# A change to a kernel

A Trainium2 kernel in raw Bass. Each change is traced through the code before it is run; then its result is given, and at the end why.

## The inputs

From the reference program:

~~~python
kernel_name = 'mk_flamingo_gated_d1_seqx_r4_d77ec5'
~~~

The reference program's inputs, by name, type and shape:

~~~text
x: float32 [4, 512, 512]
itok_BxS_13_99985: int32 [4, 512]
ctx_2048: float32 [4, 512, 512]
g_xattn: float32 [1]
g_ffn: float32 [1]
L0_ffn_w_gate: float32 [2048, 512]
L0_ffn_w_up: float32 [2048, 512]
L0_ffn_w_down: float32 [512, 2048]
~~~

## The kernel

This version passes the check below. Parts that the changes do not touch are left out, as marked.

~~~python
from contextlib import ExitStack
import concourse.bass as bass
from concourse import mybir
F32 = mybir.dt.float32
F32R = mybir.dt.float32r
BF16 = mybir.dt.bfloat16
I32 = mybir.dt.int32
ALU = mybir.AluOpType
ACT = mybir.ActivationFunctionType
AX_X = mybir.AxisListType.X
P = 128
T = 2048
D = 512
F = 2048
E = 4
NT = T // P
DC = D // P
FC = F // P
NQ = F // 512
VOCAB = 25000
PER_EXPERT = VOCAB // E
NI = NT + E - 1
N_LEAD = NT - 3
LN_EPS = 1e-5
Q_EPS = 1e-5
QB = 128.0
MAGIC = 12582912.0
HAD_SCALE = float(F) ** -0.5
C_ID, C_H, C_TRI, C_ONE, C_IOTA = 0, P, 2 * P, 3 * P, 4 * P
C_TOK, C_ROW = 5 * P, 5 * P + NT
C_PART, C_N = 5 * P + 2 * NT, 5 * P + 2 * NT + 4
def ds(i, n=1):
    return bass.ds(i, n)
class Steps:
    def __init__(self, eng, sem, base=0):
        self.eng, self.sem, self.base, self.n = eng, sem, base, 0
    def did(self, ins):
        ins.then_inc(self.sem, 1)
        self.n += 1
    def wait(self):
        self.eng.wait_ge(self.sem, self.base + self.n)
def gated_moe_bitnet_kernel(nc, x, ids, ctxt, wgate, wup, wdown, gates, consts, out):
    with ExitStack() as persistent:
        def sb(name, shape, dt, stack=persistent):
            return stack.enter_context(nc.sbuf_tensor(name, shape, dt))
        def sem(name):
            return persistent.enter_context(nc.semaphore(name))
        cst = sb("cst", [P, C_N], F32)
        ident = cst[:, C_ID:C_ID + P]
        had = cst[:, C_H:C_H + P]
        ident_bf = sb("ident_bf", [P, P], BF16)
        xs = sb("xs", [P, NT, D], F32)
        wq = sb("wq", [P, 3, DC * F], BF16)
        order = sb("order", [P, NT], I32)
        gate_in = sb("gate_in", [P, 2], F32)
        tanh_g = sb("tanh_g", [P, 2], F32)
        wabs = sb("wabs", [P, 4], F32)
        wsum = sb("wsum", [P, 3], F32)
        wmean = sb("wmean", [P, 3], F32)
        wscale = sb("wscale", [P, 3], F32)
        gate_c = sb("gate_c", [P, 1], F32)
        up_c = sb("up_c", [P, 1], F32)
        down_c = sb("down_c", [P, 1], F32)
        spacer = sb("spacer", [P, 1], F32)
        neg_half = sb("neg_half", [P, 1], F32)
        item_stats = sb("item_stats", [P, 2, 6], F32)
        item_mv = sb("item_mv", [P, 2, 2], F32)
        item_var = sb("item_var", [P, 2], F32)
        item_rstd = sb("item_rstd", [P, 2], F32)
        ffn_stats = sb("ffn_stats", [P, 2, 6], F32)
# ... lines 71 to 76 stand in the diff
        xqs = sb("xqs", [P, 2], F32)
# ... lines 78 to 93 stand in the diff
        member = sb("member", [P, E, NT], F32, early)
        total = sb("total", [P, E * NT], F32, early)
        incl = sb("incl", [P, E * NT], F32, early)
        excl = sb("excl", [P, E * NT], F32, early)
        place = sb("place", [P, E, NT], F32, early)
        pos = sb("pos", [P, NT], F32, early)
        pos_i = sb("pos_i", [P, NT], I32, early)
        hi_i = sb("hi_i", [P, NT], I32, early)
        lo_i = sb("lo_i", [P, NT], I32, early)
# ... lines 103 to 108 stand in the diff
        cut = sb("cut", [P, E], F32, early)
        cut_row = sb("cut_row", [P, E], F32, early)
        cut_place = sb("cut_place", [P, E], F32, early)
        tile_e = sb("tile_e", [P, NT], F32, early)
# ... lines 113 to 121 stand in the diff
        xq = sb("xq", [P, 2, D], BF16, late)
        xqT = sb("xqT", [P, 2, DC, P], BF16, late)
        sg = sb("sg", [P, 2, 512], F32, late)
        prod = sb("prod", [P, 2, FC, P], F32, late)
        bfly = sb("bfly", [P, FC, P], F32, late)
        mixed = sb("mixed", [P, 2, FC, P], F32, late)
        mT = sb("mT", [P, 2, 4, P], F32, late)
        y = sb("y", [P, 2, F], F32, late)
        yq = sb("yq", [P, 2, F], BF16, late)
# ... lines 131 to 136 left out
        res = sb("res", [P, 2, D], F32, late)
        late.close()
        bank = [persistent.enter_context(nc.psum_tensor(f"bank{b}", [P, 512], F32)) for b in range(8)]
        ps_xT, ps_h, ps_aT, ps_y, ps_rank, ps_order, ps_wsum = (bank[b] for b in (0, 1, 2, 3, 4, 5, 6))
        ps_gate, ps_up, ps_mT, ps_had, ps_yT, ps_down, ps_xqT = bank[0], (bank[1], bank[2]), *bank[3:8]
        yT_bf = ps_yT[:, :].bitcast(BF16).rearrange("p (b m) -> p b m", m=P)
        xqT_bf = ps_xqT[:, 0:D // 2].bitcast(BF16).rearrange("p (b m) -> p b m", m=P)
        in_small = sem("in_small")
        in_slot = [sem(f"in_slot{c}") for c in range(4)]
        gathered = [sem(f"gathered{t}") for t in range(4)]
        dve_step, pool_step, act_step = sem("dve_step"), sem("pool_step"), sem("act_step")
        member_set, rank_done, picks_set, order_done, order_set = map(
            sem, ("member_set", "rank_done", "picks_set", "order_done", "order_set"))
        tables_set, tanh_done, id_bf_set = sem("tables_set"), sem("tanh_done"), sem("id_bf_set")
        ct_hi_set, ct_lo_set = sem("ct_hi_set"), sem("ct_lo_set")
        stats_set, rstd_set, xn_set = sem("stats_set"), sem("rstd_set"), sem("xn_set")
        xT_done, xT_hi_set, xT_lo_set = sem("xT_done"), sem("xT_hi_set"), sem("xT_lo_set")
        h_done, sil_set, act_set = sem("h_done"), sem("sil_set"), sem("act_set")
        aT_done, aT_hi_set, aT_lo_set = sem("aT_done"), sem("aT_hi_set"), sem("aT_lo_set")
        y_done, item_done = sem("y_done"), sem("item_done")
# ... lines 157 to 162 stand in the diff
        had_done, y_set = sem("had_done"), sem("y_set")
        yqs_set, yround_set, yq_set = sem("yqs_set"), sem("yround_set"), sem("yq_set")
        yT_done, yqT_set, down_done, res_set = sem("yT_done"), sem("yqT_set"), sem("down_done"), sem("res_set")
        stored = [sem("stored0"), sem("stored1")]
        res_free = sem("res_free")
# ... lines 168 to 170 left out
        def _(sp):
            sp.dma_start(idt[:, :], ids).then_inc(in_small, 16)
            sp.dma_start(cst[:, :], consts).then_inc(in_small, 16)
            sp.dma_start(gate_in[:, :], gates).then_inc(in_small, 16)
            for e in range(E):
                sp.dma_start(stage[:, e, :], ctxt[:, e, :]).then_inc(in_slot[e], 16)
            for w in range(3):
                for c in range(4):
                    if w == 0:
                        sp.wait_ge(ct_lo_set, c + 1)
                    else:
                        sp.wait_ge(wq_set, 4 * (w - 1) + c + 1)
                    sp.dma_start(stage[:, c, :], W_DRAM[w][:, c, :]).then_inc(in_slot[c], 16)
        @block.gpsimd
        def _(pool):
            nc.gpsimd.memset(neg_half[:, :], -0.5).then_inc(pool_step, 1)
# ... lines 187 to 217 stand in the diff
                    pool.indirect_dma_start(out=out, in_=res[:, r % 2, :], in_offset=None,
                                            out_offset=bass.IndirectOffsetOnAxis(ap=order[:, r:r + 1], axis=0),
                                            bounds_check=T - 1).then_inc(stored[r % 2], 16)
                    if r >= 1:
                        pool.wait_ge(stored[(r - 1) % 2], 16 * ((r - 1) // 2 + 1))
                        pool.nop().then_inc(res_free, 1)
            pool.wait_ge(stored[0], 16 * (NT // 2))
            pool.wait_ge(stored[1], 16 * (NT // 2))
        @block.tensor
        def _(pe):
            def f32_transposes(bank_, src, done):
                for c in range(4):
                    last = nc.tensor.transpose(bank_[:, c * P:(c + 1) * P], src(c), ident)
                last.then_inc(done, 1)
            pe.wait_ge(in_small, 48)
            pe.wait_ge(member_set, 1)
            m = member[:, :, :].rearrange("p e t -> p (e t)")
            nc.tensor.matmul(ps_rank[:, 0:64], cst[:, C_TRI:C_TRI + P], m, start=True, stop=True)
            nc.tensor.matmul(ps_order[:, 64:128], cst[:, C_ONE:C_ONE + P], m, start=True,
# ... lines 237 to 243 stand in the diff
                return pe.value_load(exp_tab[0:1, ds(k)], min_val=0, max_val=E - 1)
            def product(bank_, lhs_hi, lhs_lo, e, done):
                last = None
                for c in range(DC):
                    cols = slice(c * P, (c + 1) * P)
                    for n, (l, r) in enumerate(((lhs_hi, ct_hi), (lhs_hi, ct_lo), (lhs_lo, ct_hi))):
                        last = nc.tensor.matmul(bank_[:, :], l[:, cols], r[:, ds(e * DC + c), :],
                                                start=(c == 0 and n == 0), stop=(c == DC - 1 and n == 2))
                last.then_inc(done, 1)
            def x_transposes(k, b):
                pe.wait_ge(xn_set, k + 1)
                f32_transposes(ps_xT, lambda c: xn[:, b, c * P:(c + 1) * P], xT_done)
            def up_product(k, b, first=False):
                e = expert_of(k)
                pe.wait_ge(xT_hi_set, k + 1)
# ... lines 259 to 265 stand in the diff
            def down_product(k):
                e = expert_of(k)
                pe.wait_ge(aT_hi_set, k + 1)
                pe.wait_ge(aT_lo_set, k + 1)
                product(ps_y, aT_hi[:, :], aT_lo[:, :], e, y_done)
            x_transposes(0, 0)
            pe.wait_ge(ct_hi_set, E)
            pe.wait_ge(ct_lo_set, E)
            pe.wait_ge(tables_set, 1)
            up_product(0, 0, first=True)
            x_transposes(1, 1)
            a_transposes(0)
# ... lines 278 to 288 stand in the diff
            down_product(NI - 1)
            def x_int_transposes(t, b):
                pe.wait_ge(xq_set, t + 1)
                for c in range(DC):
                    last = nc.tensor.transpose(xqT_bf[:, c, :], xq[:, b, c * P:(c + 1) * P], ident_bf[:, :])
                last.then_inc(xqT_done, 1)
            def body(t, b, gu=True, had_=True, down=True, xt=True):
                for n in range(NQ):
# ... lines 297 to 300 left out
                    if gu:
                        if n == 0:
                            pe.wait_ge(xqT_set, t + 1)
                        q = t * NQ + n
                        if not (isinstance(q, int) and q == 0):
                            pe.wait_ge(sg_set, q)
                        for c in range(DC):
                            last = nc.tensor.matmul(ps_gate[:, :], xqT[:, b, c, :],
                                                    wq[:, 0, c * F + 512 * n:c * F + 512 * (n + 1)],
                                                    start=(c == 0), stop=(c == DC - 1))
                        last.then_inc(gate_done, 1)
                        if not (isinstance(q, int) and q < 2):
                            pe.wait_ge(prod_set, q - 1)
                        for c in range(DC):
                            last = nc.tensor.matmul(ps_up[n % 2][:, :], xqT[:, b, c, :],
                                                    wq[:, 1, c * F + 512 * n:c * F + 512 * (n + 1)],
                                                    start=(c == 0), stop=(c == DC - 1))
                        last.then_inc(up_done, 1)
                    if down and n >= 2:
                        h = n - 2
                        pe.wait_ge(yq_set, (t - 3) * 2 + h + 1)
                        for g in range(8):
                            last = nc.tensor.transpose(yT_bf[:, g, :], yq[:, 1 - b, (8 * h + g) * P:(8 * h + g + 1) * P],
                                                       ident_bf[:, :])
                        last.then_inc(yT_done, 1)
                    if xt and n == 3:
                        x_int_transposes(t + 1, 1 - b)
                    if had_:
                        q = (t - 2) * NQ + n
                        pe.wait_ge(mT_set, q + 1)
                        if not (isinstance(q, int) and q == 0):
                            pe.wait_ge(y_set, q)
                        for c in range(4):
                            last = nc.tensor.matmul(ps_had[:, c * P:(c + 1) * P], mT[:, n % 2, c, :], had,
                                                    start=True, stop=True)
                        last.then_inc(had_done, 1)
# ... lines 337 to 354 stand in the diff
            for t in range(NT - 2, NT + 3):
                body(t, t % 2, gu=t < NT, had_=t < NT + 2, xt=t < NT - 1)
        @block.scalar
# ... lines 358 to 370 stand in the diff
            def a_upper(k):
                act_e.wait_ge(aT_done, k + 1)
                nc.scalar.activation(aT_hi[:, :], ps_aT[:, :], ACT.Copy).then_inc(aT_hi_set, 1)
            def weight_abs(w, c):
                act_e.wait_ge(in_slot[c], w * 16 + 32)
                nc.scalar.activation(wq[:, 2, c * F:(c + 1) * F], stage[:, c, :], ACT.Abs,
                                     accum_out=wabs[:, c:c + 1]).then_inc(wabs_set, 1)
            def weight_round(w, c):
                act_e.wait_ge(wclip_set, w * 4 + (c + 1))
                act_e.wait_ge(ct_hi_set, E)
                nc.scalar.activation(wq[:, ds(w), c * F:(c + 1) * F].rearrange("p a n -> p (a n)"), stage[:, c, :], ACT.Copy,
                                     bias=-MAGIC).then_inc(wq_set, 1)
            x_upper(0, 0)
            silu_h(0)
            x_upper(1, 1)
            a_upper(0)
# ... lines 387 to 399 stand in the diff
                act_e.wait_ge(xqT_done, t + 1)
                nc.scalar.activation(xqT[:, b, :, :], xqT_bf[:, :, :], ACT.Copy).then_inc(xqT_set, 1)
            def body(t, b, gu=True, had_=True, rnd=True, xt=True):
                for n in range(NQ):
                    if had_:
                        q = (t - 2) * NQ + n
                        act_e.wait_ge(mT_done, q + 1)
                        if not (isinstance(q, int) and q < 2):
                            act_e.wait_ge(had_done, q - 1)
                        nc.scalar.activation(mT[:, n % 2, :, :].rearrange("p c m -> p (c m)"), ps_mT[:, :],
                                             ACT.Copy).then_inc(mT_set, 1)
                    if gu:
                        q = t * NQ + n
# ... lines 413 to 418 stand in the diff
                        h = n - 2
                        act_e.wait_ge(yT_done, (t - 3) * 2 + h + 1)
                        if not (isinstance(t, int) and t == 3):
                            act_e.wait_ge(down_done, (t - 4) * 2 + h + 1)
                        nc.scalar.activation(yqT[:, h, :, :], yT_bf[:, :, :], ACT.Copy).then_inc(yqT_set, 1)
                    if xt and n == 3:
                        x_int_evacuate(t + 1, 1 - b)
                    if had_:
                        q = (t - 2) * NQ + n
                        act_e.wait_ge(had_done, q + 1)
# ... lines 429 to 443 stand in the diff
            for t in range(NT - 2, NT + 3):
                body(t, t % 2, gu=t < NT, had_=t < NT + 2, xt=t < NT - 1)
        @block.vector
        def _(dve):
            tt, ts, stt = nc.vector.tensor_tensor, nc.vector.tensor_scalar, nc.vector.scalar_tensor_tensor
            st = Steps(dve, dve_step)
            dve.wait_ge(in_small, 48)
            for e in range(1, E):
                st.did(ts(member[:, e, :], idt[:, :], float(PER_EXPERT * e), None, ALU.is_ge))
            nc.vector.tensor_copy(ident_bf[:, :], ident).then_inc(id_bf_set, 1)
            st.did(nc.vector.memset(incl[:, :], 1.0))
            st.wait()
            st.did(ts(member[:, 0, :], member[:, 1, :], -1.0, 1.0, ALU.mult, ALU.add))
            for e in range(1, E - 1):
                last = tt(member[:, e, :], member[:, e, :], member[:, e + 1, :], ALU.subtract)
            last.then_inc(member_set, 1)
            def ct_lower(e):
                dve.wait_ge(ct_hi_set, e + 1)
                hi = ct_hi[:, e * DC:(e + 1) * DC, :].rearrange("p c n -> p (c n)")
                lo = ct_lo[:, e * DC:(e + 1) * DC, :].rearrange("p c n -> p (c n)")
                tt(lo, stage[:, e, :], hi.bitcast(F32), ALU.subtract).then_inc(ct_lo_set, 1)
            dve.wait_ge(rank_done, 1)
            st.did(nc.vector.tensor_copy(total[:, :], ps_order[:, 64:128]))
            st.wait()
            st.did(nc.vector.tensor_tensor_scan(excl[:, :], incl[:, :], total[:, :], 0.0, ALU.mult, ALU.add))
            st.wait()
            st.did(tt(excl[:, :], excl[:, :], total[:, :], ALU.subtract))
            st.wait()
            pl = place[:, :, :].rearrange("p e t -> p (e t)")
            st.did(tt(pl, ps_rank[:, 0:64], excl[:, :], ALU.add))
            st.wait()
            st.did(tt(pl, pl, member[:, :, :].rearrange("p e t -> p (e t)"), ALU.mult))
            st.wait()
            st.did(nc.vector.tensor_reduce(pos[:, :], place[:, :, :].rearrange("p e t -> p t e"), AX_X, ALU.add))
            st.wait()
            st.did(nc.vector.tensor_copy(pos_i[:, :], pos[:, :]))
            st.wait()
            st.did(ts(hi_i[:, :], pos_i[:, :], 7, None, ALU.logical_shift_right))
            st.did(ts(lo_i[:, :], pos_i[:, :], P - 1, None, ALU.bitwise_and))
            st.wait()
            st.did(nc.vector.tensor_copy(hi_f[:, :], hi_i[:, :]))
            st.did(nc.vector.tensor_copy(lo_f[:, :], lo_i[:, :]))
            st.wait()
            st.did(tt(pick_tile[:, :, :], cst[:, C_IOTA:C_IOTA + NT].unsqueeze(1).to_broadcast([P, NT, NT]),
                      hi_f[:, :].unsqueeze(2).to_broadcast([P, NT, NT]), ALU.is_equal))
# ... lines 489 to 499 stand in the diff
            firsts = excl[:, :].rearrange("p (e t) -> p e t", e=E)[:, :, 0]
            st.did(nc.vector.tensor_copy(start[:, 0:E], firsts))
            st.did(nc.vector.memset(start[:, E:E + 1], float(T)))
            st.did(nc.vector.tensor_copy(start_i[:, :], firsts))
            st.wait()
            st.did(ts(cut_i[:, :], start_i[:, :], 7, None, ALU.logical_shift_right))
            st.did(ts(tile_e[:, :], row0, start[:, 1:2], None, ALU.is_ge))
            st.did(ts(place_e[:, :], places, start[:, 1:2], None, ALU.is_ge))
            for e in range(2, E):
                st.wait()
                st.did(stt(tile_e[:, :], row0, start[:, e:e + 1], tile_e[:, :], ALU.is_ge, ALU.add))
                st.did(stt(place_e[:, :], places, start[:, e:e + 1], place_e[:, :], ALU.is_ge, ALU.add))
            st.wait()
            st.did(tt(base_mask[:, :], place_e[:, :], tile_e[:, :], ALU.is_equal))
            st.did(ts(cut[:, :], cut_i[:, :], float(NT - 1), None, ALU.min))
            st.wait()
            st.did(ts(cut_row[:, :], cut[:, :], float(P), None, ALU.mult))
            st.wait()
            st.did(ts(cut_place[:, :], cut_row[:, :], part, None, ALU.add))
            st.wait()
            st.did(tt(cut_mask[:, :, 0], cut_place[:, 1:E], start[:, 1:E], ALU.is_ge))
            st.did(tt(cut_mask[:, :, 1], cut_place[:, 1:E], start[:, 2:E + 1], ALU.is_lt))
            st.did(tt(cut_mask[:, :, 2], cut_row[:, 1:E], start[:, 1:E], ALU.not_equal))
            st.wait()
            st.did(tt(cut_mask[:, :, 3], cut_mask[:, :, 0], cut_mask[:, :, 1], ALU.mult))
            st.wait()
            st.did(tt(cut_mask[:, :, 3], cut_mask[:, :, 3], cut_mask[:, :, 2], ALU.mult))
            st.wait()
            dve.wait_ge(tanh_done, 1)
            g = tanh_g[:, 0:1]
            L, X = N_LEAD, N_LEAD + E - 1
            st.did(ts(weight[:, 0:L], base_mask[:, 0:L], g, None, ALU.mult))
            st.did(ts(weight[:, L:X], cut_mask[:, :, 3], g, None, ALU.mult))
            st.did(ts(weight[:, X:NI], base_mask[:, L:NT], g, None, ALU.mult))
            nc_copy = nc.vector.tensor_copy
            st.did(nc_copy(exp_tab[:, 0:L], tile_e[:, 0:L]))
            st.did(nc_copy(exp_tab[:, L:X], cst[:, C_IOTA + 1:C_IOTA + E]))
            st.did(nc_copy(exp_tab[:, X:NI], tile_e[:, L:NT]))
# ... lines 538 to 544 stand in the diff
            def rows(tau):
                return xs[:, ds(tau), :].rearrange("p a n -> p (a n)")
            def stats(k, b, s):
                tau = tile_of(k)
                s.did(nc.vector.bn_stats(item_stats[:, b, :], rows(tau)))
                s.wait()
                nc.vector.memset(spacer[:, :], 0.0)
                nc.vector.bn_aggr(item_mv[:, b, :], item_stats[:, b, :]).then_inc(stats_set, 1)
            def normalise(k, b):
                tau = tile_of(k)
                dve.wait_ge(rstd_set, k + 1)
                dve.wait_ge(stats_set, k + 1)
                ts(xn[:, b, :], rows(tau), item_mv[:, b, 0:1], item_rstd[:, b:b + 1], ALU.subtract,
# ... lines 558 to 564 stand in the diff
            def a_lower(k):
                dve.wait_ge(aT_hi_set, k + 1)
                tt(aT_lo[:, :], ps_aT[:, :], aT_hi[:, :].bitcast(F32), ALU.subtract).then_inc(aT_lo_set, 1)
            def update(k):
                tau = tile_of(k)
# ... lines 570 to 589 stand in the diff
                for i in range(6):
# ... lines 591 to 599 stand in the diff
                        s.wait()
                        s.did(ts(wmean[:, ds(w)], wsum[:, ds(w)], 1.0 / (D * F), Q_EPS, ALU.mult, ALU.max))
# ... lines 602 to 652 stand in the diff
                s.wait()
                s.did(nc.vector.reciprocal(yrec[:, b:b + 1], yamax[:, b:b + 1]))
# ... lines 655 to 664 stand in the diff
                tt(prod[:, b, 4 * n:4 * n + 4, :].rearrange("p c m -> p (c m)"), ps_up[n % 2][:, :],
                   sg[:, n % 2, :], ALU.mult).then_inc(prod_set, 1)
            def butterfly(t, b, n, s):
                src = (prod[:, b, :, :], bfly[:, :, :], prod[:, b, :, :], bfly[:, :, :])[n]
                dst = (bfly[:, :, :], prod[:, b, :, :], bfly[:, :, :], mixed[:, b, :, :])[n]
                src, dst = (a.rearrange("p (g two h) m -> p g two (h m)", two=2, h=2 ** n) for a in (src, dst))
                s.wait()
                if n == 3 and not (isinstance(t, int) and t < 2):
                    dve.wait_ge(mT_done, (t - 2) * NQ + NQ)
                s.did(tt(dst[:, :, 0], src[:, :, 0], src[:, :, 1], ALU.add))
                last = tt(dst[:, :, 1], src[:, :, 0], src[:, :, 1], ALU.subtract)
                if n == 3:
                    last.then_inc(mixed_set, 1)
                else:
                    s.did(last)
            def finish(t, b):
                dve.wait_ge(down_done, t * 2 + 2)
                dve.wait_ge(res_free, t + 1)
                stt(res[:, b, :], ps_down[:, :], out_s[:, ds(t)], rows(t), ALU.mult, ALU.add).then_inc(res_set, 1)
            def body(t, b, s, gu=True, bf=True, rnd=True, fin=True, ln=True):
                o = 1 - b
                for n in range(NQ):
                    if ln and n == 0:
                        ln_stats(t + 1, o, s)
                    if rnd and n == 0:
                        y_scale(t - 3, o, s)
                    if gu:
                        multiply(t, b, n)
                    if fin and n == 1:
                        finish(t - 4, b)
                    if bf:
# ... lines 696 to 715 stand in the diff
                    body(t + b, b, s)
                    assert s.n == per, s.n
            st.n += (NT - 6) * per
            for t in range(NT - 2, NT + 4):
# ... lines 720 to 762 left out
~~~

## The check

Each version is built for the chip and then run in the instruction-level simulator with its race detector on. The run must end, and the outputs must be finite and agree with the reference within bounds. A version can fail by a data race, a semaphore race, a deadlock, NaN or inf, wrong values, a read of memory that it has not written, or a refusal by the build. The simulator fills memory that was never written with NaN and refuses most reads of bytes that still belong to an earlier tile.

## Change 1, to the kernel above

~~~diff
--- before.py
+++ after.py
@@ -71,6 +71,10 @@
         ffn_mv = sb("ffn_mv", [P, 2, 2], F32)
         ffn_var = sb("ffn_var", [P, 2], F32)
         ffn_rstd = sb("ffn_rstd", [P, 2], F32)
+        ffn_shift = sb("ffn_shift", [P, 2], F32)
+        relu_top = sb("relu_top", [P, 1], F32)
+        minus_127 = sb("minus_127", [P, P], BF16)
+        down_sum = sb("down_sum", [P, D], BF16)
         xmax = sb("xmax", [P, 2], F32)
         xamax = sb("xamax", [P, 2], F32)
         xrec = sb("xrec", [P, 2], F32)
@@ -78,16 +82,16 @@
         gate_s = sb("gate_s", [P, 2], F32)
         up_s = sb("up_s", [P, NT], F32)
         early = ExitStack()
+        stage = sb("stage", [P, 4, 4 * D], F32, early)
         ct_hi = sb("ct_hi", [P, E * DC, D], F32R, early)
         ct_lo = sb("ct_lo", [P, E * DC, D], F32R, early)
-        stage = sb("stage", [P, 4, 4 * D], F32, early)
         scratch = sb("scratch", [P, 4, D], F32, early)
-        pick_row = scratch[:, :, :].rearrange("p a (t r) -> p (a t) r", r=P)
+        pick_row = scratch[:, 0:2, :].bitcast(BF16).rearrange("p a (t r) -> p (a t) r", r=P)
         xn = scratch[:, 0:2, :]
         sil = scratch[:, 2, :]
         act = scratch[:, 3, :]
-        xT_hi = sb("xT_hi", [P, 2, D], F32R, early)
-        xT_lo = sb("xT_lo", [P, 2, D], F32R, early)
+        xT_hi = sb("xT_hi", [P, D], F32R, early)
+        xT_lo = sb("xT_lo", [P, D], F32R, early)
         aT_hi = sb("aT_hi", [P, D], F32R, early)
         aT_lo = sb("aT_lo", [P, D], F32R, early)
         idt = sb("idt", [P, NT], I32, early)
@@ -103,6 +107,8 @@
         hi_f = sb("hi_f", [P, NT], F32, early)
         lo_f = sb("lo_f", [P, NT], F32, early)
         pick_tile = sb("pick_tile", [P, NT, NT], F32, early)
+        pick_part = sb("pick_part", [P, NT, 2, NT], BF16, early)
+        order_part = sb("order_part", [P, 2, NT], F32, early)
         start = sb("start", [P, E + 1], F32, early)
         start_i = sb("start_i", [P, E], I32, early)
         cut_i = sb("cut_i", [P, E], I32, early)
@@ -113,9 +119,9 @@
         place_e = sb("place_e", [P, NT], F32, early)
         base_mask = sb("base_mask", [P, NT], F32, early)
         cut_mask = sb("cut_mask", [P, 3, 4], F32, early)
-        weight = sb("weight", [P, NI + 1], F32, early)
-        tile_tab = sb("tile_tab", [P, NI + 1], I32, early)
-        exp_tab = sb("exp_tab", [P, NI + 1], I32, early)
+        weight = sb("weight", [P, NI + 2], F32, early)
+        tile_tab = sb("tile_tab", [P, NI + 2], I32, early)
+        exp_tab = sb("exp_tab", [P, NI + 2], I32, early)
         early.close()
         late = ExitStack()
         xn2 = sb("xn2", [P, 2, D], F32, late)
@@ -157,6 +163,9 @@
         wabs_set, wsum_done = sem("wabs_set"), sem("wsum_done")
         wclip_set, wq_set = sem("wclip_set"), sem("wq_set")
         fstats_set, frstd_set, xq_set = sem("fstats_set"), sem("frstd_set"), sem("xq_set")
+        xamax_set, factors_set, xn2_set, xqs_set, xround_set = map(
+            sem, ("xamax_set", "factors_set", "xn2_set", "xqs_set", "xround_set"))
+        down_sum_done, down_sum_set, top_set = sem("down_sum_done"), sem("down_sum_set"), sem("top_set")
         xqT_done, xqT_set = sem("xqT_done"), sem("xqT_set")
         gate_done, up_done, sg_set, prod_set = sem("gate_done"), sem("up_done"), sem("sg_set"), sem("prod_set")
         mixed_set, mT_done, mT_set = sem("mixed_set"), sem("mT_done"), sem("mT_set")
@@ -187,31 +196,55 @@
             nc.gpsimd.nop().then_inc(res_free, 1)
             nc.gpsimd.nop().then_inc(res_free, 1)
             pool.wait_ge(order_set, 1)
-            for t in range(NT):
+            n = 1
+            def gather(t):
                 pool.indirect_dma_start(out=xs[:, t, :], out_offset=None, in_=x,
                                         in_offset=bass.IndirectOffsetOnAxis(ap=order[:, t:t + 1], axis=0),
                                         bounds_check=T - 1).then_inc(gathered[min(t, 3)], 16)
-            pool.wait_ge(pool_step, 1)
-            n = 1
-            for k in range(NI + 1):
+            def item_scale(k, n):
                 b = k % 2
                 pool.wait_ge(stats_set, k + 1)
-                nc.gpsimd.tensor_scalar(item_var[:, b:b + 1], item_mv[:, b, 1:2], LN_EPS, 1.0, ALU.add,
-                                        ALU.mult).then_inc(pool_step, 1)
-                n += 1
-                pool.wait_ge(pool_step, n)
+                nc.gpsimd.tensor_scalar(item_var[:, b:b + 1], item_mv[:, b, 1:2], 1.0, LN_EPS, ALU.mult,
+                                        ALU.add).then_inc(pool_step, 1)
+                pool.wait_ge(pool_step, n + 1)
                 nc.gpsimd.tensor_tensor(item_rstd[:, b:b + 1], item_var[:, b:b + 1], neg_half[:, :],
                                         ALU.pow).then_inc(rstd_set, 1)
+                return n + 1
+            for t in range(4):
+                gather(t)
+            n = item_scale(0, n)
+            gather(4)
+            n = item_scale(1, n)
+            for t in range(5, NT):
+                gather(t)
+            for k in range(2, NI + 2):
+                n = item_scale(k, n)
+            def ffn_scale(t, n):
+                b = t % 2
+                pool.wait_ge(fstats_set, t + 1)
+                nc.gpsimd.tensor_scalar(ffn_var[:, b:b + 1], ffn_mv[:, b, 1:2], 1.0, LN_EPS, ALU.mult,
+                                        ALU.add).then_inc(pool_step, 1)
+                pool.wait_ge(pool_step, n + 1)
+                nc.gpsimd.tensor_tensor(ffn_rstd[:, b:b + 1], ffn_var[:, b:b + 1], neg_half[:, :],
+                                        ALU.pow).then_inc(pool_step, 1)
+                pool.wait_ge(pool_step, n + 2)
+                nc.gpsimd.tensor_scalar(ffn_shift[:, b:b + 1], ffn_mv[:, b, 0:1], ffn_rstd[:, b:b + 1], -1.0,
+                                        ALU.mult, ALU.mult).then_inc(frstd_set, 1)
+                return n + 2
+            def ffn_factors(t):
+                b = t % 2
+                pool.wait_ge(xamax_set, t + 1)
+                if t >= 2:
+                    pool.wait_ge(sg_set, NQ * (t - 1))
+                nc.gpsimd.tensor_scalar(gate_s[:, b:b + 1], xamax[:, b:b + 1], gate_c[:, :], 1.0, ALU.mult, ALU.mult)
+                nc.gpsimd.tensor_scalar(up_s[:, t:t + 1], xamax[:, b:b + 1], up_c[:, :], 1.0, ALU.mult,
+                                        ALU.mult).then_inc(factors_set, 1)
+            n = ffn_scale(0, n)
+            ffn_factors(0)
             for t in range(NT + 4):
-                if t < NT:
-                    b = t % 2
-                    pool.wait_ge(fstats_set, t + 1)
-                    nc.gpsimd.tensor_scalar(ffn_var[:, b:b + 1], ffn_mv[:, b, 1:2], LN_EPS, 1.0, ALU.add,
-                                            ALU.mult).then_inc(pool_step, 1)
-                    n += 1
-                    pool.wait_ge(pool_step, n)
-                    nc.gpsimd.tensor_tensor(ffn_rstd[:, b:b + 1], ffn_var[:, b:b + 1], neg_half[:, :],
-                                            ALU.pow).then_inc(frstd_set, 1)
+                if t + 1 < NT:
+                    n = ffn_scale(t + 1, n)
+                    ffn_factors(t + 1)
                 if t >= 4:
                     r = t - 4
                     pool.wait_ge(res_set, r + 1)
@@ -237,7 +270,8 @@
                              stop=True).then_inc(rank_done, 1)
             pe.wait_ge(picks_set, 1)
             for t in range(NT):
-                last = nc.tensor.matmul(ps_wsum[:, 0:NT], pick_row[:, t, :], pick_tile[:, t, :],
+                last = nc.tensor.matmul(ps_wsum[:, 0:2 * NT], pick_row[:, t, :],
+                                        pick_part[:, t, :, :].rearrange("p a t -> p (a t)"),
                                         start=(t == 0), stop=(t == NT - 1))
             last.then_inc(order_done, 1)
             def expert_of(k):
@@ -259,7 +293,7 @@
                 pe.wait_ge(xT_lo_set, k + 1)
                 if not first:
                     pe.wait_ge(act_set, k)
-                product(ps_h, xT_hi[:, b, :], xT_lo[:, b, :], e, h_done)
+                product(ps_h, xT_hi[:, :], xT_lo[:, :], e, h_done)
             def a_transposes(k):
                 pe.wait_ge(act_set, k + 1)
                 f32_transposes(ps_aT, lambda c: act[:, c * P:(c + 1) * P], aT_done)
@@ -278,11 +312,11 @@
             with pe.Fori(0, 3) as w:
                 for i in range(6):
                     k = w * 6 + (i + 1)
+                    up_product(k, (i + 1) % 2)
                     if i == 2:
                         pe.wait_ge(wabs_set, w * 4 + 4)
                         nc.tensor.matmul(ps_wsum[:, 0:4], cst[:, C_ONE:C_ONE + P],
                                          wabs[:, :], start=True, stop=True).then_inc(wsum_done, 1)
-                    up_product(k, (i + 1) % 2)
                     x_transposes(k + 1, i % 2)
                     down_product(k - 1)
                     a_transposes(k)
@@ -337,18 +371,27 @@
                     if down and n >= 2:
                         h = n - 2
                         pe.wait_ge(yqT_set, (t - 3) * 2 + h + 1)
-                        if h == 0 and not (isinstance(t, int) and t == 3):
-                            pe.wait_ge(res_set, t - 3)
+                        if h == 0:
+                            if not (isinstance(t, int) and t == 3):
+                                pe.wait_ge(res_set, t - 3)
+                            nc.tensor.matmul(ps_down[:, :], minus_127[:, :], down_sum[:, :], start=True, stop=False)
                         for g in range(8):
                             last = nc.tensor.matmul(ps_down[:, :], yqT[:, h, g, :],
                                                     wq[:, 2, (8 * h + g) * D:(8 * h + g + 1) * D],
-                                                    start=(h == 0 and g == 0), stop=(h == 1 and g == 7))
+                                                    start=False, stop=(h == 1 and g == 7))
                         last.then_inc(down_done, 1)
             pe.wait_ge(id_bf_set, 1)
             x_int_transposes(0, 0)
             pe.wait_ge(wq_set, 12)
             for t in range(4):
                 body(t, t % 2, had_=t >= 2, down=t >= 3)
+                if t == 0:
+                    for g in range(FC):
+                        last = nc.tensor.matmul(ps_down[:, :], ident_bf[:, :], wq[:, 2, g * D:(g + 1) * D],
+                                                start=(g == 0), stop=(g == FC - 1))
+                    last.then_inc(down_sum_done, 1)
+                    pe.wait_ge(down_sum_set, 1)
+                    pe.wait_ge(top_set, 1)
             with pe.Fori(4, NT - 2, 2) as t:
                 for b in range(2):
                     body(t + b, b)
@@ -358,13 +401,14 @@
         def _(act_e):
             act_e.wait_ge(in_small, 48)
             nc.scalar.activation(tanh_g[:, :], gate_in[:, :], ACT.Tanh).then_inc(tanh_done, 1)
+            nc.scalar.activation(item_var[:, :], gate_in[:, :], ACT.Silu).then_inc(act_step, 1)
             for e in range(E):
                 act_e.wait_ge(in_slot[e], 16)
                 nc.scalar.activation(ct_hi[:, e * DC:(e + 1) * DC, :].rearrange("p c n -> p (c n)"), stage[:, e, :],
                                      ACT.Copy).then_inc(ct_hi_set, 1)
             def x_upper(k, b):
                 act_e.wait_ge(xT_done, k + 1)
-                nc.scalar.activation(xT_hi[:, b, :], ps_xT[:, :], ACT.Copy).then_inc(xT_hi_set, 1)
+                nc.scalar.activation(xT_hi[:, :], ps_xT[:, :], ACT.Copy).then_inc(xT_hi_set, 1)
             def silu_h(k, first=False):
                 act_e.wait_ge(h_done, k + 1)
                 nc.scalar.activation(sil, ps_h[:, :], ACT.Silu).then_inc(sil_set, 1)
@@ -387,13 +431,14 @@
             with act_e.Fori(0, 3) as w:
                 for i in range(6):
                     k = w * 6 + (i + 1)
-                    if i < 2:
-                        weight_abs(w, 2 * i)
-                        weight_abs(w, 2 * i + 1)
+                    if 1 <= i <= 2:
+                        weight_abs(w, 2 * i - 1)
                     if i >= 3:
                         weight_round(w, i - 3)
                     silu_h(k)
                     x_upper(k + 1, i % 2)
+                    if i < 2:
+                        weight_abs(w, 2 * i)
                     a_upper(k)
                 weight_round(w, 3)
             def x_int_evacuate(t, b):
@@ -413,6 +458,8 @@
                         act_e.wait_ge(gate_done, q + 1)
                         if not (isinstance(q, int) and q < 2):
                             act_e.wait_ge(prod_set, q - 1)
+                        if n == 0:
+                            act_e.wait_ge(factors_set, t + 1)
                         nc.scalar.activation(sg[:, n % 2, :], ps_gate[:, :], ACT.Silu,
                                              scale=gate_s[:, b:b + 1]).then_inc(sg_set, 1)
                     if rnd and n >= 2:
@@ -429,15 +476,37 @@
                         if n == 0 and not (isinstance(t, int) and t < 4):
                             act_e.wait_ge(yq_set, (t - 4) * 2 + 2)
                         nc.scalar.activation(y[:, b, 512 * n:512 * (n + 1)], ps_had[:, :], ACT.Copy).then_inc(y_set, 1)
+                    if xt and n == 0:
+                        ln_normalise(t + 1, 1 - b)
                     if rnd and n < 2:
                         if n == 0:
                             act_e.wait_ge(yqs_set, t - 3 + 1)
                         half = y[:, 1 - b, 1024 * n:1024 * (n + 1)]
                         nc.scalar.activation(half, half, ACT.Copy, bias=MAGIC,
                                              scale=yqs[:, 1 - b:2 - b]).then_inc(yround_set, 1)
+                        act_e.wait_ge(yround_set, (t - 3) * 2 + n + 1)
+                        nc.scalar.activation(yq[:, 1 - b, 1024 * n:1024 * (n + 1)], half, ACT.Relu, scale=-1.0,
+                                             bias=relu_top[:, :]).then_inc(yq_set, 1)
+                    if xt and n == 1:
+                        ln_round(t + 1, 1 - b)
+            def ln_normalise(t, b):
+                act_e.wait_ge(frstd_set, t + 1)
+                act_e.wait_ge(ct_hi_set, E)
+                nc.scalar.activation(xn2[:, b, :], xs[:, ds(t), :].rearrange("p a n -> p (a n)"), ACT.Identity,
+                                     scale=ffn_rstd[:, b:b + 1], bias=ffn_shift[:, b:b + 1]).then_inc(xn2_set, 1)
+            def ln_round(t, b):
+                act_e.wait_ge(xqs_set, t + 1)
+                nc.scalar.activation(xn2[:, b, :], xn2[:, b, :], ACT.Copy, bias=MAGIC,
+                                     scale=xqs[:, b:b + 1]).then_inc(xround_set, 1)
+            ln_normalise(0, 0)
+            ln_round(0, 0)
             x_int_evacuate(0, 0)
+            act_e.wait_ge(top_set, 1)
             for t in range(4):
                 body(t, t % 2, had_=t >= 2, rnd=t >= 3)
+                if t == 0:
+                    act_e.wait_ge(down_sum_done, 1)
+                    nc.scalar.activation(down_sum[:, :], ps_down[:, :], ACT.Copy).then_inc(down_sum_set, 1)
             with act_e.Fori(4, NT - 2, 2) as t:
                 for b in range(2):
                     body(t + b, b)
@@ -489,11 +558,16 @@
             st.did(tt(pick_row, cst[:, C_IOTA:C_IOTA + P].unsqueeze(1).to_broadcast([P, NT, P]),
                       lo_f[:, :].unsqueeze(2).to_broadcast([P, NT, P]), ALU.is_equal))
             st.wait()
-            tt(pick_tile[:, :, :], pick_tile[:, :, :],
-               cst[:, C_TOK:C_TOK + NT].unsqueeze(2).to_broadcast([P, NT, NT]), ALU.mult).then_inc(picks_set, 1)
+            tt(pick_part[:, :, 0, :], pick_tile[:, :, :],
+               cst[:, C_IOTA:C_IOTA + NT].unsqueeze(2).to_broadcast([P, NT, NT]), ALU.mult)
+            ts(pick_part[:, :, 1, :], pick_tile[:, :, :], cst[:, C_PART:C_PART + 1], None,
+               ALU.mult).then_inc(picks_set, 1)
             ct_lower(0)
             dve.wait_ge(order_done, 1)
-            nc.vector.tensor_copy(order[:, :], ps_wsum[:, 0:NT]).then_inc(order_set, 1)
+            st.did(nc.vector.tensor_copy(order_part[:, :, :].rearrange("p a t -> p (a t)"), ps_wsum[:, 0:2 * NT]))
+            st.wait()
+            stt(order[:, :], order_part[:, 0, :], float(P), order_part[:, 1, :], ALU.mult,
+                ALU.add).then_inc(order_set, 1)
             row0 = cst[:, C_ROW:C_ROW + NT]
             places = cst[:, C_TOK:C_TOK + NT]
             part = cst[:, C_PART:C_PART + 1]
@@ -538,7 +612,7 @@
             st.did(nc_copy(tile_tab[:, 0:L], cst[:, C_IOTA:C_IOTA + L]))
             st.did(nc_copy(tile_tab[:, L:X], cut[:, 1:E]))
             st.did(nc_copy(tile_tab[:, X:NI], cst[:, C_IOTA + L:C_IOTA + NT]))
-            nc.vector.memset(tile_tab[:, NI:NI + 1], 0).then_inc(tables_set, 1)
+            nc.vector.memset(tile_tab[:, NI:NI + 2], 0).then_inc(tables_set, 1)
             dve.wait_ge(tables_set, 1)
             def tile_of(k):
                 return dve.value_load(tile_tab[0:1, ds(k)], min_val=0, max_val=NT - 1)
@@ -558,7 +632,7 @@
                    ALU.mult).then_inc(xn_set, 1)
             def x_lower(k, b):
                 dve.wait_ge(xT_hi_set, k + 1)
-                tt(xT_lo[:, b, :], ps_xT[:, :], xT_hi[:, b, :].bitcast(F32), ALU.subtract).then_inc(xT_lo_set, 1)
+                tt(xT_lo[:, :], ps_xT[:, :], xT_hi[:, :].bitcast(F32), ALU.subtract).then_inc(xT_lo_set, 1)
             def act_mul(k):
                 dve.wait_ge(sil_set, k + 1)
                 tt(act, ps_h[:, :], sil, ALU.mult).then_inc(act_set, 1)
@@ -570,20 +644,21 @@
                 dve.wait_ge(y_done, k + 1)
                 stt(rows(tau), ps_y[:, :], weight[:, ds(k)], rows(tau), ALU.mult, ALU.add).then_inc(item_done, 1)
             dve.wait_ge(gathered[0], 16)
+            ct_lower(1)
             stats(0, 0, st)
-            ct_lower(1)
-            normalise(0, 0)
             dve.wait_ge(gathered[1], 16)
             stats(1, 1, st)
             ct_lower(2)
+            normalise(0, 0)
             ct_lower(3)
+            x_lower(0, 0)
             normalise(1, 1)
-            x_lower(0, 0)
+            dve.wait_ge(gathered[2], 16)
+            stats(2, 0, st)
             act_mul(0)
             x_lower(1, 1)
+            normalise(2, 0)
             a_lower(0)
-            dve.wait_ge(gathered[2], 16)
-            dve.wait_ge(gathered[3], 16 * (NT - 3))
             base, per = st.n, 6 + 3 + 4
             with dve.Fori(0, 3) as w:
                 s = Steps(dve, dve_step, w * per + base)
@@ -591,9 +666,12 @@
                     k = w * 6 + (i + 1)
                     b = (i + 1) % 2
                     c = i - 2
-                    if i:
-                        dve.wait_ge(item_done, k - 1)
-                    stats(k + 1, 1 - b, s)
+                    def clip_above(c):
+                        s.did(ts(stage[:, c, :], stage[:, c, :], wscale[:, ds(w)], 1.0, ALU.mult, ALU.min))
+                    if i >= 3:
+                        clip_above(c)
+                    act_mul(k)
+                    x_lower(k + 1, 1 - b)
                     if i == 2:
                         dve.wait_ge(wsum_done, w + 1)
                         s.did(nc.vector.tensor_reduce(wsum[:, ds(w)], ps_wsum[:, 0:4], AX_X, ALU.add))
@@ -602,51 +680,48 @@
                         s.wait()
                         s.did(nc.vector.reciprocal(wscale[:, ds(w)], wmean[:, ds(w)]))
                         s.wait()
+                        clip_above(c)
+                    if i == 0:
+                        dve.wait_ge(gathered[3], 16 * (NT - 3))
+                    else:
+                        dve.wait_ge(item_done, k - 1)
+                    stats(k + 2, b, s)
                     if i >= 2:
-                        s.did(ts(stage[:, c, :], stage[:, c, :], wscale[:, ds(w)], 1.0, ALU.mult, ALU.min))
-                    normalise(k + 1, 1 - b)
-                    if i >= 2:
-                        s.wait()
                         ts(stage[:, c, :], stage[:, c, :], -1.0, MAGIC, ALU.max, ALU.add).then_inc(wclip_set, 1)
-                    act_mul(k)
-                    x_lower(k + 1, 1 - b)
                     update(k - 1)
+                    normalise(k + 2, b)
                     a_lower(k)
                 dve.wait_ge(item_done, w * 6 + 6)
                 assert s.n == per
             st.n += 3 * per
-            update(NI - 1)
-            dve.wait_ge(wq_set, 12)
+            dve.wait_ge(wq_set, 9)
+            st.did(nc.vector.memset(relu_top[:, :], MAGIC + QB - 1))
+            nc.vector.memset(minus_127[:, :], 1 - QB).then_inc(top_set, 1)
             st.did(ts(gate_c[:, :], wmean[:, 0:1], 1.0 / QB, None, ALU.mult))
             st.did(ts(up_c[:, :], wmean[:, 1:2], HAD_SCALE / QB, None, ALU.mult))
-            st.did(ts(down_c[:, :], wmean[:, 2:3], tanh_g[:, 1:2], 1.0 / QB, ALU.mult, ALU.mult))
-            dve.wait_ge(item_done, NI)
+            st.did(ts(down_c[:, :], wmean[:, 2:3], tanh_g[:, 1:2], -1.0 / QB, ALU.mult, ALU.mult))
+            st.wait()
             def ln_stats(t, b, s):
                 s.did(nc.vector.bn_stats(ffn_stats[:, b, :], rows(t)))
                 s.wait()
                 nc.vector.memset(spacer[:, :], 0.0)
                 nc.vector.bn_aggr(ffn_mv[:, b, :], ffn_stats[:, b, :]).then_inc(fstats_set, 1)
-            def ln_normalise(t, b, s):
-                dve.wait_ge(frstd_set, t + 1)
-                dve.wait_ge(fstats_set, t + 1)
-                s.did(ts(xn2[:, b, :], rows(t), ffn_mv[:, b, 0:1], ffn_rstd[:, b:b + 1], ALU.subtract, ALU.mult))
+            def ln_max(t, b, s):
+                dve.wait_ge(xn2_set, t + 1)
+                s.did(nc.vector.tensor_reduce(xmax[:, b:b + 1], xn2[:, b, :], AX_X, ALU.max,
+                                              apply_absolute_value=True))
                 s.wait()
-                s.did(nc.vector.tensor_reduce(xmax[:, b:b + 1], xn2[:, b, :], AX_X, ALU.max, apply_absolute_value=True))
+                ts(xamax[:, b:b + 1], xmax[:, b:b + 1], Q_EPS, None, ALU.max).then_inc(xamax_set, 1)
+                dve.wait_ge(xamax_set, t + 1)
+                s.did(nc.vector.reciprocal(xrec[:, b:b + 1], xamax[:, b:b + 1]))
                 s.wait()
-                s.did(ts(xamax[:, b:b + 1], xmax[:, b:b + 1], Q_EPS, None, ALU.max))
-                s.wait()
-                s.did(nc.vector.reciprocal(xrec[:, b:b + 1], xamax[:, b:b + 1]))
-                s.did(ts(gate_s[:, b:b + 1], xamax[:, b:b + 1], gate_c[:, :], None, ALU.mult))
-                s.did(ts(up_s[:, ds(t)], xamax[:, b:b + 1], up_c[:, :], None, ALU.mult))
-                s.wait()
-                s.did(ts(xqs[:, b:b + 1], xrec[:, b:b + 1], QB, None, ALU.mult))
-            def ln_quantise(t, b, s):
-                s.wait()
-                s.did(ts(xn2[:, b, :], xn2[:, b, :], xqs[:, b:b + 1], MAGIC, ALU.mult, ALU.add))
-                s.wait()
+                ts(xqs[:, b:b + 1], xrec[:, b:b + 1], QB, None, ALU.mult).then_inc(xqs_set, 1)
+            def ln_quantise(t, b):
+                dve.wait_ge(xround_set, t + 1)
                 ts(xq[:, b, :], xn2[:, b, :], MAGIC, QB - 1, ALU.subtract, ALU.min).then_inc(xq_set, 1)
             def y_scale(t, b, s):
                 dve.wait_ge(y_set, t * NQ + NQ)
+                dve.wait_ge(factors_set, t + 1)
                 s.did(nc.vector.tensor_reduce(ymax[:, b:b + 1], y[:, b, :], AX_X, ALU.max, apply_absolute_value=True))
                 s.wait()
                 s.did(ts(yamax[:, b:b + 1], ymax[:, b:b + 1], up_s[:, ds(t)], Q_EPS, ALU.mult, ALU.max))
@@ -655,10 +730,6 @@
                 s.did(ts(out_s[:, ds(t)], yamax[:, b:b + 1], down_c[:, :], None, ALU.mult))
                 s.wait()
                 ts(yqs[:, b:b + 1], yrec[:, b:b + 1], up_s[:, ds(t)], QB, ALU.mult, ALU.mult).then_inc(yqs_set, 1)
-            def y_quantise(t, b, h):
-                dve.wait_ge(yround_set, t * 2 + (h + 1))
-                ts(yq[:, b, 1024 * h:1024 * (h + 1)], y[:, b, 1024 * h:1024 * (h + 1)], MAGIC, QB - 1,
-                   ALU.subtract, ALU.min).then_inc(yq_set, 1)
             def multiply(t, b, n):
                 dve.wait_ge(sg_set, t * NQ + (n + 1))
                 dve.wait_ge(up_done, t * NQ + (n + 1))
@@ -696,20 +767,20 @@
                         if n == 0:
                             dve.wait_ge(prod_set, (t - 1) * NQ + NQ)
                         butterfly(t - 1, o, n, s)
-                    if rnd and n in (1, 2):
-                        y_quantise(t - 3, o, n - 1)
-                    if ln and n == 1:
-                        ln_normalise(t + 1, o, s)
+                    if ln and n == 0:
+                        ln_max(t + 1, o, s)
                     if ln and n == 2:
-                        ln_quantise(t + 1, o, s)
+                        ln_quantise(t + 1, o)
             def flags(t):
                 return dict(gu=t < NT, bf=1 <= t <= NT, rnd=3 <= t < NT + 3, fin=4 <= t, ln=t < NT - 1)
             ln_stats(0, 0, st)
-            ln_normalise(0, 0, st)
-            ln_quantise(0, 0, st)
+            ln_max(0, 0, st)
+            ln_quantise(0, 0)
+            update(NI - 1)
+            dve.wait_ge(item_done, NI)
             for t in range(4):
                 body(t, t % 2, st, **flags(t))
-            base, per = st.n, 20
+            base, per = st.n, 14
             with dve.Fori(4, NT - 2, 2) as t:
                 for b in range(2):
                     s = Steps(dve, dve_step, (t + (b - 4)) * per + base)
~~~

### Trace

1. Hunks in order.
- Persistent adds: `ffn_shift`, `relu_top`, `minus_127`, `down_sum`.
- `stage` becomes the first early tensor; `pick_row` is bf16 in scratch 0:2; `xT_hi`/`xT_lo` lose a slot; `pick_part` and `order_part` are new; the tables have NI+2 = 21 columns.
- Seven new semaphores, and `top_set`.
- Pool: gathers interleave with `item_scale`; `ffn_scale`, `ffn_factors`.
- PE: 32-column order matmul, `up_product` before the wsum matmul, a -127 correction matmul, a column-sum pass into ps_down (bank 6).
- ACT: Silu into `item_var`, moved `weight_abs`, LN normalise and round, Relu quantise, `down_sum`.
- DVE: split order, stats and normalise one item further ahead, `per` 20 to 14, `update(NI - 1)` later, `wq_set` wait 9.

2. Order table. `scratch[:, 0:2, :]` as bf16 gives 2 x 1024 values, and (a t) r is 16 x 128. Factors up to 127 and the one-hots are exact in bf16, and both matmul operands are bf16. `float(P)` times part 0 plus part 1 is the old token number. `st.wait()` separates `order_part` from its reader. normalise(0,0) overwrites scratch only after `order_done`. This closes.

3. Layout. Stage slots are 8192 bytes. Late starts with xn2 4096, xq 2048, xqT 2048: exactly slot 0. `dve.wait_ge(wq_set, 9)` means weight_round(2,0) is complete. sg at 8192 onward is written by ACT after `gate_done`, which PE gives after `wq_set` 12. prod follows sg. bfly reaches ct_hi at 32768, and its first write follows `item_done` NI. Pick structures are long dead. Space shrinks early by more than most additions, so there is no pressure.

4. ACT's Silu writes `item_var`, and Pool writes it later. ACT is strict FIFO; ct_hi_set follows, ct_lower(0) waits for it, and stats_set follows on DVE, which Pool waits for. Ordered.

5. Single xT buffer. ACT runs `silu_h(k)` (h_done k+1) before `x_upper(k + 1)`, so up_product(k) has finished reading. x_lower(k+1) waits xT_hi_set k+2. PE rewrites ps_xT after waiting xT_lo_set k+1. In the prologue up_product(0) precedes both x_upper(1) and x_lower(1). Safe.

6. Item indices. k runs 1..18, so stats(k+2) reaches 20; `tile_tab[:, NI:NI + 2]` is written and Pool serves 2..20. Slot b = k%2 holds k+2. The xn slot was read by x_transposes(k), and x_lower(k) waited behind it. item_mv of item k was read by Pool before rstd_set k+1, which normalise(k) waited for. Pool's item_rstd write waits for a stats_set that follows normalise(k). Fine.

7. Steps. Stats 6, wsum 3, clips 4: 13. Each clip's second half sits after the `s.wait()` inside stats, so its read is covered. Pool: memset gives 1, item_scale(0,1) waits 2, and 21 items give n = 22. ffn_scale waits n+1 and n+2. All exact.

8. Does an update meet a lookahead read of the same xs tile? In iteration k stats(k+2) follows `item_done` k-1, so update(k-2) has landed. At i = 0 the previous trip ended with `item_done, w * 6 + 6`, which covers it too. Next come `update(k - 1)` and `normalise(k + 2, b)`, with only rstd_set and stats_set waits between; neither follows the update. Item 12 is tile 12 and item 15 is tile cut[3]. At k = 13 the pair is update(12), normalise(15). They share a tile only if the third boundary lies in rows 1536..1663. Values would survive, because the rows item 12 changes have weight zero in item 15 and the others get row + 0. A read-after-write on VectorE with no semaphore is still unsafe by the Trainium skill's VectorE page. Other distance-3 pairs (10 and cut[1], 11 and cut[2], 13..15 against tiles 13..15) need skewed boundaries. The boundary depends on ids that are not printed, so this is possible, not certain.

9. Weight pipeline. Abs 0 falls in i=0, 1 and 2 in i=1, 3 at the start of i=2. PE's wsum needs wabs_set w*4+4 after up_product(k). DVE reaches x_lower(k+1) at i=2, whose transposes follow the wsum matmul and use xn already normalised. ACT's round at i=3 needs wclip from DVE's i=2. No cycle.

10. FFN factors. gate_c and up_c are complete by `st.wait()` before fstats_set. Pool's gate_s write waits sg_set NQ*(t-1), so tile t-2's Silus are done. ACT waits factors_set t+1, and y_scale waits it for up_s. xamax for t+1 is rewritten after xn2_set t+1, behind DVE's own chain: frstd for t+1 follows ffn_factors(t) on Pool. ffn_shift, written after an extra pool_step wait, equals -mean*rstd. Each reuse closes.

11. Deadlock in body t. DVE n=0 gives fstats t+2, Pool scales, ACT normalises in n=0, DVE maxes, ACT rounds at the end of n=1, DVE quantises at n=2, PE transposes at n=3. Pool's scatter for t-5 needs res_set from earlier bodies. At t=0 PE sums into bank 6 after body(0), ACT copies after its body(0), and PE then waits down_sum_set and top_set. It advances.

12. Quantised down path. Relu(MAGIC+127 - yround) is 127 - yint clamped at 0: range 0..255, exact in bf16. `down_sum` is at most 16 in magnitude, exact. The -127 matmul starts the group, which yields -sum(w*yint); `-1.0 / QB` restores the sign. It comes after the res_set wait. ACT waits yround_set (t-3)*2+n+1 before the Relu; relu_top is covered by top_set. The yq slot was freed by yT_done waits in body t-2.

13. Body count: ln_stats 1, butterfly 7, ln_max 2, y_scale 4 make 14, matching. Moving `update(NI - 1)` past ln_quantise(0,0) is safe: it writes tile 15, while tile 0 is read after item_done 18, and bank 3 is reused only from t=2. xn2 reuse follows quantise of the same slot one body earlier.

14. Weighing. One possible data race stands, update(12) against normalise(15), and it is met only when cut[3] is 12. No certain fault was found. Apart from that, the riskiest new access is xn2/xq over stage slot 0, closed by `dve.wait_ge(wq_set, 9)`. A pass is expected with modest confidence; if it fails, a data race on xs is the likeliest way.

Verdict before the run: it passes the check (chance of passing: 60 in 100).

### Result

The version passed the check.

## Why change 1 passed

A near version deadlocked:

~~~text
DeadlockException: Deadlock detected!
simulate(): machine quiescent with 6 timeline(s) still parked — deadlock:
  Core 0: PL waits for DVE, DVE waits for ACT, ACT waits for PL.
  The program has branches, so an instruction said to be still to come may never run.
  Core 0: PL is stuck at I-271 (RegisterMove, just before kernel.py:251): res_set (Sem168) is 0 and must be >= 1. DVE I-4259 (TensorScalarPtr, kernel.py:754) would add 1, but comes 12 instructions after I-4237, where DVE is stuck; 7 more instructions would add to it.
[cut]
~~~

From that version to this one:

~~~diff
--- before.py
+++ after.py
@@ -242,10 +242,10 @@
             n = ffn_scale(0, n)
             ffn_factors(0)
-            for t in range(NT + 3):
+            for t in range(NT + 4):
                 if t + 1 < NT:
                     n = ffn_scale(t + 1, n)
                     ffn_factors(t + 1)
-                if t >= 3:
-                    r = t - 3
+                if t >= 4:
+                    r = t - 4
                     pool.wait_ge(res_set, r + 1)
                     pool.indirect_dma_start(out=out, in_=res[:, r % 2, :], in_offset=None,
~~~

The easiest place to break is Pool's final loop, which serves LN scales and scatters from one in-order stream. DVE's `finish(t - 4, b)` runs at n == 1 of body t, after `ln_max(t + 1, o, s)` at n == 0. That call waits for ACT's `xn2_set`, and ACT waits for Pool's `frstd_set`.

Here iteration t of Pool runs `ffn_scale(t + 1, n)` first and only then waits for `res_set` with `r = t - 4`. For t = 4, tile 5 is scaled before Pool waits for res_set 1, so body 4 can go on to finish(0).

The near version used `r = t - 3`. Its iteration 3 scaled tile 4, then waited for res_set 1. finish(0) lay beyond ln_max(5), which needed the scale of tile 5 from Pool's iteration 4. The message shows this ring: PL waits for DVE, DVE for ACT, ACT for PL, with `res_set` 0 and needing 1. It does not name the waits of DVE and ACT; ln_max and ln_normalise are likely.

The rule comes from the code and the message: an engine's stream must not wait for an increment that itself depends on later work of that stream.

The trace in hindsight. The forecast was right. Step 11 decided it: DVE's n=0 chain through Pool and ACT was followed, and the scatter that precedes tile t+1's scale is r = t-5, whose finish ran in body t-1.

Steps 10, 13 and 14 hold false words. Step 10: "xamax for t+1 is rewritten after xn2_set t+1"; ln_max(t+1) waits for xn2_set t+2. Step 13: "quantise of the same slot one body earlier"; the slot's previous tile t-1 is quantised in body t-2, two bodies earlier. Step 14: "One possible data race stands"; step 8 itself lists other pairs of the same kind, such as item 10 with cut[1].

The pass settles the deadlock question for these inputs. Step 8's tile overlap depends on the ids, so for other ids the pass leaves it open, on the chip too. Step 13's word that bank 3 is reused only from t=2 leans on left-out PE lines (297 to 300); the printed `had_=t >= 2` agrees with it.

To carry over. When one engine's loop both feeds a software pipeline and drains it, check for each drain wait that the increment does not lie behind work needing that engine's next feed; shifting the drain by one trip can close the ring.
